# A change to a kernel

A Trainium2 kernel in Tile for eight cores. Each change is traced through the code before it is run; then its result is given, and at the end why.

## The inputs

From the reference program:

~~~python
kernel_name = 'mk_seq_postln_d1_jaxref_r8_8e675a'
~~~

The reference program's inputs, by name, type and shape, before any split over the cores:

~~~text
L0_attn_x: bfloat16 [4, 512, 256]
L0_attn_Wq: bfloat16 [256, 256]
L0_attn_bq: bfloat16 [256]
L0_attn_Wk: bfloat16 [256, 256]
L0_attn_bk: bfloat16 [256]
L0_attn_Wv: bfloat16 [256, 256]
L0_attn_bv: bfloat16 [256]
L0_attn_Wo: bfloat16 [256, 256]
L0_attn_bo: bfloat16 [256]
L0_ffn_w_gate: bfloat16 [256, 8]
L0_ffn_w_gate_up: bfloat16 [8, 256, 256]
L0_ffn_w_down: bfloat16 [8, 128, 256]
L0_ffn_w_sh_gate_up: bfloat16 [256, 1024]
L0_ffn_w_sh_down: bfloat16 [512, 256]
~~~

## The kernel

This version passes the check below.

~~~python
import numpy as np
import ml_dtypes
import concourse.bass as bass
import concourse.tile as tile
from concourse import mybir
from concourse.libnrt import PhysicalAddress
from concourse.replica_groups import get_dma_mask_from_physical, logical_to_physical_core_id
BF = mybir.dt.bfloat16
F32 = mybir.dt.float32
ACT = mybir.ActivationFunctionType
ALU = mybir.AluOpType
ENG = mybir.EngineType
def input_shard_spec():
    return {"L0_attn_x": (("core_a", "core_b"), None, None)}
def _constants(nc):
    bf = ml_dtypes.bfloat16
    blk = np.kron(np.eye(8), np.ones((16, 16))).astype(np.float32)
    mask = np.concatenate([blk, blk[:, ::16]], axis=1).astype(bf)
    dec = np.exp(-np.arange(512, dtype=np.float64) / 512.0)
    deck = dec.reshape(4, 128).T.astype(np.float32).copy()
    e = (1e-6 / dec).astype(np.float32)
    hi = e.astype(bf)
    mid = (e - hi.astype(np.float32)).astype(bf)
    lo = (e - hi.astype(np.float32) - mid.astype(np.float32)).astype(bf)
    return (
        nc.inline_tensor(mask, "c_mask"),
        nc.inline_tensor(deck, "c_deck"),
        nc.inline_tensor(np.stack([hi, mid, lo]), "c_eps3"),
    )
def kernel(tc: tile.TileContext, ins: dict, outs: list) -> None:
    nc = tc.nc
    out_rows = outs[0][:].flatten_outer_dims().rearrange("(r t p) f -> t p r f", r=8, t=2)
    x = ins["L0_attn_x"][:].flatten_outer_dims()
    c_mask, c_deck, c_eps3 = _constants(nc)
    with (
        tc.sbuf_pool(name="sb", bufs=1) as sb,
        tc.sbuf_pool(name="wk", bufs=3) as wk,
        tc.psum_pool(name="ps", bufs=2) as ps,
    ):
        order = tc.manual_schedule(engines={ENG.PE, ENG.Activation, ENG.DVE, ENG.Pool, ENG.SP})
        order.__enter__()
        def bank(tag, shape, dt=F32):
            return ps.tile(shape, dt, name="p_" + tag, tag=tag)
        z = sb.tile([128, 512], BF, name="z")
        nc.vector.memset(z[:], 0.0)
        scr = sb.tile([1, 8], F32, name="scr")
        nc.vector.memset(scr[:], 1.0)
        scr2 = sb.tile([1, 8], F32, name="scr2")
        ident = sb.tile([128, 128], BF, name="ident")
        nc.gpsimd.memset(ident[:], 0.0)
        nc.gpsimd.affine_select(
            out=ident[:], in_=ident[:], compare_op=ALU.not_equal, fill=1.0, base=0,
            pattern=[[-1, 128]], channel_multiplier=1,
        )
        ones = sb.tile([128, 128], BF, name="ones")
        nc.vector.memset(ones[:], 1.0)
        mhalf = sb.tile([128, 1], F32, name="mhalf")
        nc.vector.memset(mhalf[:], -0.5)
        eps5 = sb.tile([128, 1], F32, name="eps5")
        nc.vector.memset(eps5[:], 1e-5)
        vo = sb.tile([128, 4, 2, 136], BF, name="vo")
        nc.vector.memset(vo[:, :, :, 128:136], 1.0)
        x_sb = sb.tile([128, 4, 256], BF, name="x_sb")
        xr = x.rearrange("(t p) f -> p t f", p=128)
        w4 = [sb.tile([128, 2, 256], BF, name=f"w4_{i}") for i in range(4)]
        wsrc = [ins["L0_attn_" + n][:].rearrange("(b p) m -> p b m", p=128) for n in ("Wk", "Wv", "Wq", "Wo")]
        nc.sync.dma_start(out=x_sb[:, 0:2], in_=xr[:, 0:2])
        nc.scalar.dma_start(out=w4[0][:], in_=wsrc[0])
        nc.sync.dma_start(out=x_sb[:, 2:4], in_=xr[:, 2:4])
        nc.scalar.dma_start(out=w4[1][:], in_=wsrc[1])
        nc.scalar.activation(scr2[:], scr[:], ACT.Sqrt)
        own = nc.sync.snap((nc.sync.partition_id() % 2) * 256)
        xo = sb.tile([128, 2, 256], BF, name="xo")
        nc.sync.dma_start(out=xo[:], in_=x[bass.ds(own, 256)].rearrange("(t p) f -> p t f", p=128))
        for i in range(2, 4):
            nc.sync.dma_start(out=w4[i][:], in_=wsrc[i])
        brow = sb.tile([128, 2, 256], BF, name="brow")
        nc.vector.memset(brow[:], 0.0)
        eps3 = sb.tile([128, 256], BF, name="eps3")
        nc.vector.memset(eps3[:], 0.0)
        nc.sync.dma_start(out=eps3[0:3], in_=c_eps3[:, bass.ds(own, 256)])
        nc.gpsimd.dma_start(out=brow[0:1, 0], in_=ins["L0_attn_bk"][:].unsqueeze(0))
        deck = sb.tile([128, 4], F32, name="deck")
        nc.gpsimd.dma_start(out=deck[:], in_=c_deck[:])
        bvb = sb.tile([128, 256], BF, name="bvb")
        nc.gpsimd.dma_start(out=bvb[:], in_=ins["L0_attn_bv"][:].unsqueeze(0).to_broadcast([128, 256]))
        bqc = sb.tile([128, 2], BF, name="bqc")
        nc.gpsimd.dma_start(out=bqc[:], in_=ins["L0_attn_bq"][:].rearrange("(b p) -> p b", p=128))
        mask = sb.tile([128, 136], BF, name="mask")
        nc.gpsimd.dma_start(out=mask[:], in_=c_mask[:])
        nc.gpsimd.dma_start(out=brow[0:1, 1], in_=ins["L0_attn_bo"][:].unsqueeze(0))
        wg = sb.tile([128, 2, 8], BF, name="wg")
        nc.gpsimd.dma_start(out=wg[:], in_=ins["L0_ffn_w_gate"][:].rearrange("(k p) e -> p k e", p=128))
        wsgu = sb.tile([128, 2, 1024], BF, name="wsgu")
        nc.sync.dma_start(out=wsgu[:], in_=ins["L0_ffn_w_sh_gate_up"][:].rearrange("(k p) f -> p k f", p=128))
        wgu = [sb.tile([128, 2, 2, 256], BF, name=f"wgu{i}") for i in range(4)]
        wd = [sb.tile([128, 4, 256], BF, name=f"wd{i}") for i in range(2)]
        wsd = sb.tile([128, 4, 256], BF, name="wsd")
        def load_gu(i):
            nc.sync.dma_start(
                out=wgu[i][:],
                in_=ins["L0_ffn_w_gate_up"][2 * i : 2 * i + 2].rearrange("e (k p) f -> p e k f", p=128),
            )
        load_gu(0)
        load_gu(1)
        nc.sync.dma_start(out=wsd[:], in_=ins["L0_ffn_w_sh_down"][:].rearrange("(c p) h -> p c h", p=128))
        load_gu(2)
        load_gu(3)
        for i in range(2):
            nc.sync.dma_start(out=wd[i][:], in_=ins["L0_ffn_w_down"][4 * i : 4 * i + 4].rearrange("e p h -> p e h"))
        junk = bank("c", [128, 512])
        def spin(n, cols=512):
            for _ in range(n):
                nc.tensor.matmul(junk[:, 0:cols], z[:, 0:128], z[:, 0:cols], start=True, stop=True)
        y = [sb.tile([128, 256], BF, name=f"y{t}") for t in range(2)]
        every = [sb.tile([128, 8, 256], BF, name=f"every{t}") for t in range(2)]
        coll = tc.collective(
            replica_groups=[list(range(8))], shared_outs=[every[0][:], every[1][:]], sems=2
        )
        cc = coll.__enter__()
        def gather(t):
            for arm in tc.SwitchCoreId([ENG.Pool, ENG.SP], n=256):
                rank = arm.logical % 8
                first = arm.logical - rank
                def phys(r):
                    return logical_to_physical_core_id(first + r, arm.node_id_4, trn_type="TRN2")
                def mask_from(r):
                    return get_dma_mask_from_physical(phys(r), phys(0))
                if rank == 0:
                    if t == 0:
                        cc.wait_entry_barrier(synchronizes=[every[0][:]])
                    inc = sum(bin(mask_from(r)).count("1") for r in range(1, 8))
                    nc.sync.dma_start(out=out_rows[t][:, 0], in_=y[t][:])
                    cc.wait_inc(cc.sems[t], inc, acquire=[every[t][:]])
                    nc.sync.dma_start(out=out_rows[t][:, 1:8], in_=every[t][:, 1:8])
                else:
                    to = PhysicalAddress.from_phys(phys(0))
                    cc.remote_dma(
                        every[t][:, rank],
                        y[t][:],
                        remote_sem=cc.sems[t],
                        pid=to.pnc,
                        routing_id=to.rid,
                        dma_engine_mask=mask_from(rank),
                    )
        def transposes(p, blocks, plain=False):
            for j, s in enumerate(blocks):
                if plain:
                    nc.tensor.matmul(p[:, j * 128 : (j + 1) * 128], s, ident[:], start=True, stop=True)
                else:
                    nc.tensor.transpose(p[:, j * 128 : (j + 1) * 128], s, ident[:])
        xT = sb.tile([128, 2, 512], BF, name="xT")
        wT = [sb.tile([128, 2, 256], BF, name=f"wT{i}") for i in range(4)]
        spin(4)
        def both(dst, src):
            nc.vector.tensor_copy(dst[0], src[0])
            nc.scalar.copy(dst[1], src[1])
        def x_transpose(h):
            p = bank("g", [128, 2, 256])
            transposes(
                p[:].rearrange("p k n -> p (k n)"),
                [x_sb[:, 2 * h + t, k * 128 : (k + 1) * 128] for k in range(2) for t in range(2)], True,
            )
            both([xT[:, k, h * 256 : (h + 1) * 256] for k in range(2)], [p[:, k] for k in range(2)])
        def w_transpose(i, tag, copy, plain=False):
            p = bank(tag, [128, 2, 256], F32 if plain else BF)
            transposes(
                p[:].rearrange("p k n -> p (k n)"),
                [w4[i][:, b, k * 128 : (k + 1) * 128] for k in range(2) for b in range(2)], plain,
            )
            if copy == both:
                both([wT[i][:, k] for k in range(2)], [p[:, k] for k in range(2)])
            else:
                copy(wT[i][:], p[:])
        spin(1, 256)
        x_transpose(0)
        w_transpose(0, "u", both, True)
        x_transpose(1)
        w_transpose(1, "u", both, True)
        kk = sb.tile([128, 4, 256], BF, name="kk")
        def project_k(h):
            p = bank("g", [128, 2, 256])
            for j in range(2):
                t = 2 * h + j
                nc.tensor.matmul(p[:, j], ones[:], brow[:, 0], start=True, stop=False)
                for k in range(2):
                    nc.tensor.matmul(p[:, j], xT[:, k, t * 128 : (t + 1) * 128], wT[0][:, k], start=False, stop=k == 1)
            for j in range(2):
                t = 2 * h + j
                nc.scalar.activation(kk[:, t], p[:, j], ACT.Relu, scale=deck[:, t : t + 1])
        def project_v(h):
            p = bank("u", [128, 2, 256])
            for j in range(2):
                t = 2 * h + j
                for k in range(2):
                    nc.tensor.matmul(p[:, j], xT[:, k, t * 128 : (t + 1) * 128], wT[1][:, k], start=k == 0, stop=k == 1)
            for j in range(2):
                nc.vector.tensor_add(
                    vo[:, 2 * h + j, :, 0:128],
                    p[:, j].rearrange("p (b e) -> p b e", b=2),
                    bvb[:].rearrange("p (b e) -> p b e", b=2),
                )
        xoT = sb.tile([128, 2, 256], BF, name="xoT")
        qT = sb.tile([128, 2, 256], BF, name="qT")
        project_k(0)
        w_transpose(2, "acc", nc.vector.tensor_copy)
        project_v(0)
        project_k(1)
        p = bank("acc", [128, 512], BF)
        transposes(p, [xo[:, t, k * 128 : (k + 1) * 128] for k in range(2) for t in range(2)])
        nc.vector.tensor_copy(xoT[:], p[:].rearrange("p (k n) -> p k n", k=2))
        project_v(1)
        p = bank("c", [128, 2, 256])
        for b in range(2):
            for k in range(2):
                nc.tensor.matmul(
                    p[:, b], wT[2][:, k, b * 128 : (b + 1) * 128], xoT[:, k], start=k == 0, stop=k == 1
                )
        for b in range(2):
            nc.scalar.activation(qT[:, b], p[:, b], ACT.Relu, bias=bqc[:, b : b + 1])
        w_transpose(3, "acc", nc.scalar.copy, True)
        spin(1)
        kvm = sb.tile([128, 2, 136], BF, name="kvm")
        pkv = [bank("g", [128, 136]) for b in range(2)]
        for t in range(4):
            for b in range(2):
                nc.tensor.matmul(pkv[b][:], kk[:, t, b * 128 : (b + 1) * 128], vo[:, t, b], start=t == 0, stop=t == 3)
        for b in range(2):
            nc.vector.tensor_mul(kvm[:, b], pkv[b][:], mask[:])
        po = [ps.tile([128, 256], F32, name=f"po{t}", tag="acc") for t in range(2)]
        for t in range(2):
            nc.tensor.matmul(po[t][:], ones[:], brow[:, 1], start=True, stop=False)
            nc.tensor.matmul(po[t][:], ident[:], xo[:, t], start=False, stop=False)
        at = [wk.tile([128, 2, 128], BF, name="at") for t in range(2)]
        aT = [wk.tile([128, 2, 128], BF, name="aT") for t in range(2)]
        for t in range(2):
            p = bank("u", [128, 2, 136])
            for b in range(2):
                nc.tensor.matmul(
                    p[:, b], qT[:, b, t * 128 : (t + 1) * 128], kvm[:, b], start=True, stop=False,
                    skip_group_check=True,
                )
                nc.tensor.matmul(
                    p[:, b, 128:136], eps3[:, t * 128 : (t + 1) * 128], ones[:, 0:8],
                    start=False, stop=True, skip_group_check=True,
                )
            rz = wk.tile([128, 2, 8], F32, name="rz")
            nc.vector.reciprocal(rz[:], p[:, :, 128:136])
            nc.vector.tensor_mul(
                at[t][:].rearrange("p b (h e) -> p b h e", h=8),
                p[:, :, 0:128].rearrange("p b (h e) -> p b h e", h=8),
                rz[:].unsqueeze(3).to_broadcast([128, 2, 8, 16]),
            )
        spin(1)
        def attn_transpose(t):
            p = bank("g", [128, 256], BF)
            transposes(p, [at[t][:, b] for b in range(2)])
            nc.scalar.copy(aT[t][:], p[:].rearrange("p (b n) -> p b n", b=2))
        def project_out(t):
            for b in range(2):
                nc.tensor.matmul(po[t][:], aT[t][:, b], wT[3][:, b], start=False, stop=b == 1)
        attn_transpose(0)
        spin(1)
        project_out(0)
        attn_transpose(1)
        spin(1)
        project_out(1)
        x1 = [sb.tile([128, 256], BF, name=f"x1_{t}") for t in range(2)]
        def ln_stats(src):
            st = wk.tile([128, 6], F32, name="st")
            nc.vector.bn_stats(st[:], src)
            mv = wk.tile([128, 2], F32, name="mv")
            nc.vector.bn_aggr(mv[:], st[:])
            return mv
        def rstd_act(mv):
            sd = wk.tile([128, 1], F32, name="sd")
            nc.scalar.activation(sd[:], mv[:, 1:2], ACT.Sqrt, bias=eps5[:])
            rs = wk.tile([128, 1], F32, name="rs")
            nc.vector.reciprocal(rs[:], sd[:])
            return rs
        def rstd_pool(mv):
            rs = wk.tile([128, 1], F32, name="rs")
            nc.gpsimd.tensor_scalar_add(rs[:], mv[:, 1:2], 1e-5)
            nc.gpsimd.tensor_tensor(rs[:], rs[:], mhalf[:], ALU.pow)
            return rs
        def ln_apply(dst, src, mv, rs):
            nc.vector.tensor_scalar(dst, src, mv[:, 0:1], rs[:], ALU.subtract, ALU.mult)
        st = [wk.tile([128, 6], F32, name="st") for t in range(2)]
        mv = [wk.tile([128, 2], F32, name="mv") for t in range(2)]
        sd = [wk.tile([128, 1], F32, name="sd") for t in range(2)]
        rs = [wk.tile([128, 1], F32, name="rs") for t in range(2)]
        nc.vector.bn_stats(st[0][:], po[0][:])
        nc.vector.bn_aggr(mv[0][:], st[0][:])
        nc.scalar.activation(sd[0][:], mv[0][:, 1:2], ACT.Sqrt, bias=eps5[:])
        nc.vector.bn_stats(st[1][:], po[1][:])
        nc.vector.reciprocal(rs[0][:], sd[0][:])
        nc.vector.bn_aggr(mv[1][:], st[1][:])
        ln_apply(x1[0][:], po[0][:], mv[0], rs[0])
        nc.scalar.activation(sd[1][:], mv[1][:, 1:2], ACT.Sqrt, bias=eps5[:])
        nc.scalar.activation(scr2[:], scr[:], ACT.Silu)
        nc.vector.reciprocal(rs[1][:], sd[1][:])
        x1T = [sb.tile([128, 2, 128], BF, name=f"x1T{t}") for t in range(2)]
        comb = [sb.tile([128, 8], BF, name=f"comb{t}") for t in range(2)]
        pa = [None, None]
        def x1_transpose(t):
            p = bank("c", [128, 256], BF)
            transposes(p, [x1[t][:, k * 128 : (k + 1) * 128] for k in range(2)])
            nc.vector.tensor_copy(x1T[t][:], p[:].rearrange("p (k n) -> p k n", k=2))
        def router(t):
            pl = bank("c", [128, 8])
            for k in range(2):
                nc.tensor.matmul(pl[:], x1T[t][:, k], wg[:, k], start=k == 0, stop=k == 1)
            mx = wk.tile([128, 8], F32, name="mx")
            nc.vector.max(mx[:], pl[:])
            nb = wk.tile([128, 1], F32, name="nb")
            nc.vector.tensor_scalar(nb[:], mx[:, 0:1], mx[:, 1:2], -0.5, ALU.add, ALU.mult)
            th = wk.tile([128, 8], F32, name="th")
            nc.scalar.activation(th[:], pl[:], ACT.Tanh, bias=nb[:])
            nc.vector.tensor_scalar(th[:], th[:], 0.5, 0.5, ALU.mult, ALU.add)
            nc.vector.scalar_tensor_tensor(comb[t][:], pl[:], mx[:, 1:2], th[:], ALU.is_ge, ALU.mult)
        def weight(q, j, off, k):
            if q == 0:
                return wsgu[:, k, off * 512 + j * 128 : off * 512 + (j + 1) * 128]
            e = 4 * (q - 1) + j
            return wgu[e // 2][:, e % 2, k, off * 128 : (off + 1) * 128]
        def gates(t, q, off, js=range(4), tag=None):
            p = bank(tag or "gu"[off], [128, 4, 128])
            for j in js:
                for k in range(2):
                    nc.tensor.matmul(p[:, j], weight(q, j, off, k), x1T[t][:, k], start=k == 0, stop=k == 1)
            return p
        def gate_up(t, q):
            return gates(t, q, 0), gates(t, q, 1)
        def weights_of(t, q):
            pc = bank("c", [128, 4, 128])
            for j in range(4):
                e = 4 * (q - 1) + j
                nc.tensor.matmul(
                    pc[:, j], comb[t][:, e : e + 1].to_broadcast([128, 128]), ident[:], start=True, stop=True
                )
            cb = wk.tile([128, 4, 128], BF, name="cb")
            nc.scalar.copy(cb[:], pc[:])
            return cb
        def activate(pg, pu, cb=None):
            sg = wk.tile([128, 4, 128], BF, name="sg")
            nc.scalar.activation(sg[:], pg[:], ACT.Silu)
            if cb is not None:
                sc = wk.tile([128, 4, 128], BF, name="sc")
                nc.vector.tensor_mul(sc[:], sg[:], cb[:])
                sg = sc
            act = wk.tile([128, 4, 128], BF, name="act")
            nc.vector.tensor_mul(act[:], pu[:], sg[:])
            return act
        def activate_half(pg, pu, i):
            sg = wk.tile([128, 2, 128], BF, name="sgh")
            nc.scalar.activation(sg[:], pg[:, 2 * i : 2 * i + 2], ACT.Silu)
            act = wk.tile([128, 2, 128], BF, name="acth")
            nc.vector.tensor_mul(act[:], pu[:, 2 * i : 2 * i + 2], sg[:])
            return act
        def down(t, q, act, last=False):
            for j in range(4):
                w = wsd[:, j] if q == 0 else wd[q - 1][:, j]
                nc.tensor.matmul(
                    pa[t][:], act[:, j], w, start=False, stop=last and j == 3, skip_group_check=True
                )
        def residual(t):
            pa[t] = ps.tile([128, 256], F32, name=f"pa{t}", tag="acc")
            nc.tensor.matmul(pa[t][:], ident[:], x1[t][:], start=True, stop=False, skip_group_check=True)
        spin(4)
        x1_transpose(0)
        ln_apply(x1[1][:], po[1][:], mv[1], rs[1])
        router(0)
        g = gates(0, 0, 0)
        x1_transpose(1)
        u = gates(0, 0, 1)
        residual(0)
        a00 = activate(g, u)
        cb = weights_of(0, 1)
        router(1)
        gu = gate_up(0, 1)
        a01 = activate(*gu, cb)
        down(0, 0, a00)
        cb = weights_of(0, 2)
        gu = gate_up(0, 2)
        a02 = activate(*gu, cb)
        down(0, 1, a01)
        residual(1)
        cb = weights_of(1, 1)
        gu = gate_up(1, 1)
        a11 = activate(*gu, cb)
        down(0, 2, a02, last=True)
        cb = weights_of(1, 2)
        gu = gate_up(1, 2)
        mv = ln_stats(pa[0][:])
        rs = rstd_pool(mv)
        a12 = activate(*gu, cb)
        down(1, 1, a11)
        gh = [gates(1, 0, 0, range(2 * i, 2 * i + 2)) for i in range(2)]
        uh = [gates(1, 0, 1, range(2 * i, 2 * i + 2), "uc"[i]) for i in range(2)]
        halves = [activate_half(gh[i], uh[i], i) for i in range(2)]
        ln_apply(y[0][:], pa[0][:], mv, rs)
        gather(0)
        nc.scalar.activation(scr2[:], scr[:], ACT.Sqrt)
        down(1, 2, a12)
        for i in range(2):
            for j in range(2):
                nc.tensor.matmul(
                    pa[1][:], halves[i][:, j], wsd[:, 2 * i + j], start=False, stop=i + j == 2, skip_group_check=True
                )
        mv = ln_stats(pa[1][:])
        rs = rstd_act(mv)
        ln_apply(y[1][:], pa[1][:], mv, rs)
        gather(1)
        coll.__exit__(None, None, None)
        order.__exit__(None, None, None)
~~~

## The check

Each version is built for the chip and then run in the instruction-level simulator with its race detector on. The run must end, and the outputs must be finite and agree with the reference within bounds. A version can fail by a data race, a semaphore race, a deadlock, NaN or inf, wrong values, a read of memory that it has not written, or a refusal by the build. The simulator fills memory that was never written with NaN and refuses most reads of bytes that still belong to an earlier tile. Tile gives a tile its slot at its first write; tiles of one tag take their slots in the order in which the code first writes them, while other ready work may be reordered; a deadlock over slots is found when the kernel is built. The race detector takes semaphore waits and drains, with what follows from them, as order. Queue order serves between TensorE's matmuls and transposes, except in the row-tile case below; on another engine it does not order a compute instruction's write after an earlier compute instruction's read, whatever the distance. It also counts as data races, when nothing orders them, two engines on one PSUM bank and 32-partition quadrant, reads included; two matmuls from different row tiles of one tiling mode into one bank and quadrant; and two Pool instructions in which different Q7 cores both read or both write the same 16 partitions, the cores being counted from each operand's start partition. A wait on an engine's compute instruction covers its earlier compute instructions. Most reads of SBUF or PSUM bytes last written under another tensor's name are refused, padding included.

## Change 1, to the kernel above

~~~diff
--- before.py
+++ after.py
@@ -58,39 +58,43 @@
         nc.vector.memset(mhalf[:], -0.5)
         eps5 = sb.tile([128, 1], F32, name="eps5")
         nc.vector.memset(eps5[:], 1e-5)
-        vo = sb.tile([128, 4, 2, 136], BF, name="vo")
-        nc.vector.memset(vo[:, :, :, 128:136], 1.0)
         x_sb = sb.tile([128, 4, 256], BF, name="x_sb")
         xr = x.rearrange("(t p) f -> p t f", p=128)
         w4 = [sb.tile([128, 2, 256], BF, name=f"w4_{i}") for i in range(4)]
         wsrc = [ins["L0_attn_" + n][:].rearrange("(b p) m -> p b m", p=128) for n in ("Wk", "Wv", "Wq", "Wo")]
-        nc.sync.dma_start(out=x_sb[:, 0:2], in_=xr[:, 0:2])
-        nc.scalar.dma_start(out=w4[0][:], in_=wsrc[0])
-        nc.sync.dma_start(out=x_sb[:, 2:4], in_=xr[:, 2:4])
-        nc.scalar.dma_start(out=w4[1][:], in_=wsrc[1])
-        nc.scalar.activation(scr2[:], scr[:], ACT.Sqrt)
-        own = nc.sync.snap((nc.sync.partition_id() % 2) * 256)
-        xo = sb.tile([128, 2, 256], BF, name="xo")
-        nc.sync.dma_start(out=xo[:], in_=x[bass.ds(own, 256)].rearrange("(t p) f -> p t f", p=128))
-        for i in range(2, 4):
-            nc.sync.dma_start(out=w4[i][:], in_=wsrc[i])
         brow = sb.tile([128, 2, 256], BF, name="brow")
         nc.vector.memset(brow[:], 0.0)
         eps3 = sb.tile([128, 256], BF, name="eps3")
         nc.vector.memset(eps3[:], 0.0)
+        nc.sync.dma_start(out=x_sb[:, 0:2], in_=xr[:, 0:2])
+        nc.scalar.dma_start(out=w4[0][:], in_=wsrc[0])
+        nc.sync.dma_start(out=x_sb[:, 2:4], in_=xr[:, 2:4])
+        nc.scalar.dma_start(out=w4[2][:], in_=wsrc[2])
+        nc.scalar.activation(scr2[:], scr[:], ACT.Sqrt)
+        nc.sync.dma_start(out=brow[0:1, 0], in_=ins["L0_attn_bk"][:].unsqueeze(0))
+        own = nc.sync.snap((nc.sync.partition_id() % 2) * 256)
+        xo = sb.tile([128, 2, 256], BF, name="xo")
+        nc.sync.dma_start(out=xo[:], in_=x[bass.ds(own, 256)].rearrange("(t p) f -> p t f", p=128))
+        nc.sync.dma_start(out=w4[3][:], in_=wsrc[3])
         nc.sync.dma_start(out=eps3[0:3], in_=c_eps3[:, bass.ds(own, 256)])
-        nc.gpsimd.dma_start(out=brow[0:1, 0], in_=ins["L0_attn_bk"][:].unsqueeze(0))
+        nc.gpsimd.dma_start(out=w4[1][:], in_=wsrc[1])
         deck = sb.tile([128, 4], F32, name="deck")
         nc.gpsimd.dma_start(out=deck[:], in_=c_deck[:])
+        mask = sb.tile([128, 136], BF, name="mask")
+        nc.gpsimd.dma_start(out=mask[:], in_=c_mask[:])
         bvb = sb.tile([128, 256], BF, name="bvb")
         nc.gpsimd.dma_start(out=bvb[:], in_=ins["L0_attn_bv"][:].unsqueeze(0).to_broadcast([128, 256]))
-        bqc = sb.tile([128, 2], BF, name="bqc")
-        nc.gpsimd.dma_start(out=bqc[:], in_=ins["L0_attn_bq"][:].rearrange("(b p) -> p b", p=128))
-        mask = sb.tile([128, 136], BF, name="mask")
-        nc.gpsimd.dma_start(out=mask[:], in_=c_mask[:])
+        bqc = sb.tile([128, 2], F32, name="bqc")
+        bqh = sb.tile([128, 2], BF, name="bqh")
+        nc.gpsimd.dma_start(out=bqh[:], in_=ins["L0_attn_bq"][:].rearrange("(b p) -> p b", p=128))
         nc.gpsimd.dma_start(out=brow[0:1, 1], in_=ins["L0_attn_bo"][:].unsqueeze(0))
         wg = sb.tile([128, 2, 8], BF, name="wg")
         nc.gpsimd.dma_start(out=wg[:], in_=ins["L0_ffn_w_gate"][:].rearrange("(k p) e -> p k e", p=128))
+        bvm = sb.tile([128, 2, 128], BF, name="bvm")
+        nc.gpsimd.tensor_mul(
+            bvm[:], bvb[:].rearrange("p (b e) -> p b e", b=2), mask[:, 0:128].unsqueeze(1).to_broadcast([128, 2, 128])
+        )
+        nc.gpsimd.tensor_copy(bqc[:], bqh[:])
         wsgu = sb.tile([128, 2, 1024], BF, name="wsgu")
         nc.sync.dma_start(out=wsgu[:], in_=ins["L0_ffn_w_sh_gate_up"][:].rearrange("(k p) f -> p k f", p=128))
         wgu = [sb.tile([128, 2, 2, 256], BF, name=f"wgu{i}") for i in range(4)]
@@ -172,99 +176,125 @@
                 both([wT[i][:, k] for k in range(2)], [p[:, k] for k in range(2)])
             else:
                 copy(wT[i][:], p[:])
+        kk = sb.tile([128, 4, 256], BF, name="kk")
+        def bias_k():
+            p = bank("g", [128, 2, 256])
+            nc.tensor.matmul(
+                p[:], ones[:], brow[:, 0].unsqueeze(1).to_broadcast([128, 2, 256]),
+                start=True, stop=False, skip_group_check=True,
+            )
+            return p
+        def project_k(h, p):
+            for j in range(2):
+                t = 2 * h + j
+                for k in range(2):
+                    nc.tensor.matmul(
+                        p[:, j], xT[:, k, t * 128 : (t + 1) * 128], wT[0][:, k],
+                        start=False, stop=k == 1, skip_group_check=True,
+                    )
+            nc.vector.tensor_scalar(kk[:, 2 * h], p[:, 0], 0.0, deck[:, 2 * h : 2 * h + 1], ALU.max, ALU.mult)
+            nc.scalar.activation(kk[:, 2 * h + 1], p[:, 1], ACT.Relu, scale=deck[:, 2 * h + 1 : 2 * h + 2])
         spin(1, 256)
         x_transpose(0)
         w_transpose(0, "u", both, True)
         x_transpose(1)
-        w_transpose(1, "u", both, True)
-        kk = sb.tile([128, 4, 256], BF, name="kk")
-        def project_k(h):
-            p = bank("g", [128, 2, 256])
-            for j in range(2):
-                t = 2 * h + j
-                nc.tensor.matmul(p[:, j], ones[:], brow[:, 0], start=True, stop=False)
-                for k in range(2):
-                    nc.tensor.matmul(p[:, j], xT[:, k, t * 128 : (t + 1) * 128], wT[0][:, k], start=False, stop=k == 1)
-            for j in range(2):
-                t = 2 * h + j
-                nc.scalar.activation(kk[:, t], p[:, j], ACT.Relu, scale=deck[:, t : t + 1])
-        def project_v(h):
-            p = bank("u", [128, 2, 256])
-            for j in range(2):
-                t = 2 * h + j
-                for k in range(2):
-                    nc.tensor.matmul(p[:, j], xT[:, k, t * 128 : (t + 1) * 128], wT[1][:, k], start=k == 0, stop=k == 1)
-            for j in range(2):
-                nc.vector.tensor_add(
-                    vo[:, 2 * h + j, :, 0:128],
-                    p[:, j].rearrange("p (b e) -> p b e", b=2),
-                    bvb[:].rearrange("p (b e) -> p b e", b=2),
-                )
+        w_transpose(2, "u", both, True)
+        pk = [bias_k() for h in range(2)]
+        project_k(0, pk[0])
+        project_k(1, pk[1])
         xoT = sb.tile([128, 2, 256], BF, name="xoT")
         qT = sb.tile([128, 2, 256], BF, name="qT")
-        project_k(0)
-        w_transpose(2, "acc", nc.vector.tensor_copy)
-        project_v(0)
-        project_k(1)
-        p = bank("acc", [128, 512], BF)
+        gT = sb.tile([128, 2, 256], BF, name="gT")
+        pg = [ps.tile([128, 256], F32, name=f"pg{m}", tag="acc") for m in range(2)]
+        pc = bank("c", [128, 64])
+        ksum = pc[:, 0:16].rearrange("p (b h) -> p b h", b=2)
+        den = pc[:, 16:48].rearrange("p (t b h) -> p t b h", t=2, b=2)
+        def x_k(t):
+            for m in range(2):
+                nc.tensor.matmul(
+                    pg[m][:], x_sb[:, t, m * 128 : (m + 1) * 128], kk[:, t], start=t == 0, stop=t == 3
+                )
+        w_transpose(1, "u", nc.vector.tensor_copy)
+        x_k(0)
+        x_k(1)
+        p = bank("u", [128, 512], BF)
         transposes(p, [xo[:, t, k * 128 : (k + 1) * 128] for k in range(2) for t in range(2)])
-        nc.vector.tensor_copy(xoT[:], p[:].rearrange("p (k n) -> p k n", k=2))
-        project_v(1)
-        p = bank("c", [128, 2, 256])
+        nc.scalar.copy(xoT[:], p[:].rearrange("p (k n) -> p k n", k=2))
+        x_k(2)
+        x_k(3)
+        both([gT[:, m] for m in range(2)], [pg[m][:] for m in range(2)])
+        for b in range(2):
+            for t in range(4):
+                nc.tensor.matmul(
+                    ksum[:, b], kk[:, t, b * 128 : (b + 1) * 128], ones[:, 0:8], start=t == 0, stop=t == 3
+                )
+        kz = sb.tile([128, 2, 8], BF, name="kz")
+        nc.vector.tensor_mul(kz[:], ksum, mask[:, 128:136].unsqueeze(1).to_broadcast([128, 2, 8]))
+        ks = sb.tile([128, 2], F32, name="ks")
+        nc.vector.tensor_copy(ks[:], ksum[:, :, 0])
+        bvk = sb.tile([128, 2, 128], BF, name="bvk")
+        for b in range(2):
+            nc.gpsimd.tensor_scalar_mul(bvk[:, b], bvm[:, b], ks[:, b : b + 1])
+        p = bank("g", [128, 2, 256])
         for b in range(2):
             for k in range(2):
                 nc.tensor.matmul(
                     p[:, b], wT[2][:, k, b * 128 : (b + 1) * 128], xoT[:, k], start=k == 0, stop=k == 1
                 )
+        nc.scalar.activation(qT[:, 0], p[:, 0], ACT.Relu, bias=bqh[:, 0:1])
+        nc.vector.tensor_scalar(qT[:, 1], p[:, 1], bqc[:, 1:2], 0.0, ALU.add, ALU.max)
+        kvm = sb.tile([128, 2, 128], BF, name="kvm")
+        p = bank("g", [128, 2, 128])
         for b in range(2):
-            nc.scalar.activation(qT[:, b], p[:, b], ACT.Relu, bias=bqc[:, b : b + 1])
-        w_transpose(3, "acc", nc.scalar.copy, True)
-        spin(1)
-        kvm = sb.tile([128, 2, 136], BF, name="kvm")
-        pkv = [bank("g", [128, 136]) for b in range(2)]
-        for t in range(4):
+            for m in range(2):
+                nc.tensor.matmul(
+                    p[:, b], gT[:, m, b * 128 : (b + 1) * 128], wT[1][:, m, b * 128 : (b + 1) * 128],
+                    start=m == 0, stop=m == 1,
+                )
+        nc.vector.tensor_mul(kvm[:], p[:], mask[:, 0:128].unsqueeze(1).to_broadcast([128, 2, 128]))
+        for t in range(2):
             for b in range(2):
-                nc.tensor.matmul(pkv[b][:], kk[:, t, b * 128 : (b + 1) * 128], vo[:, t, b], start=t == 0, stop=t == 3)
-        for b in range(2):
-            nc.vector.tensor_mul(kvm[:, b], pkv[b][:], mask[:])
+                nc.tensor.matmul(
+                    den[:, t, b], qT[:, b, t * 128 : (t + 1) * 128], kz[:, b], start=True, stop=False
+                )
+                nc.tensor.matmul(
+                    den[:, t, b], eps3[:, t * 128 : (t + 1) * 128], ones[:, 0:8], start=False, stop=True
+                )
+        rz = sb.tile([128, 2, 2, 8], BF, name="rz")
+        with nc.allow_low_precision(reason="rounded like the matmul operands"):
+            nc.vector.reciprocal(rz[:], den)
+        w_transpose(3, "u", nc.scalar.copy, True)
+        pz = bank("u", [128, 2, 256])
+        for t in range(2):
+            for b in range(2):
+                nc.tensor.matmul(
+                    pz[:, b, t * 128 : (t + 1) * 128],
+                    rz[:, t, b].unsqueeze(2).to_broadcast([128, 8, 16]), ident[:], start=True, stop=True,
+                )
+        zb = sb.tile([128, 2, 256], BF, name="zb")
+        nc.scalar.copy(zb[:], pz[:])
+        pn = []
+        for t in range(2):
+            p = bank("g", [128, 2, 128])
+            for b in range(2):
+                for i, w in enumerate((bvk, kvm)):
+                    nc.tensor.matmul(
+                        p[:, b], w[:, b], qT[:, b, t * 128 : (t + 1) * 128], start=i == 0, stop=i == 1
+                    )
+            pn.append(p)
         po = [ps.tile([128, 256], F32, name=f"po{t}", tag="acc") for t in range(2)]
         for t in range(2):
             nc.tensor.matmul(po[t][:], ones[:], brow[:, 1], start=True, stop=False)
             nc.tensor.matmul(po[t][:], ident[:], xo[:, t], start=False, stop=False)
-        at = [wk.tile([128, 2, 128], BF, name="at") for t in range(2)]
         aT = [wk.tile([128, 2, 128], BF, name="aT") for t in range(2)]
         for t in range(2):
-            p = bank("u", [128, 2, 136])
-            for b in range(2):
-                nc.tensor.matmul(
-                    p[:, b], qT[:, b, t * 128 : (t + 1) * 128], kvm[:, b], start=True, stop=False,
-                    skip_group_check=True,
-                )
-                nc.tensor.matmul(
-                    p[:, b, 128:136], eps3[:, t * 128 : (t + 1) * 128], ones[:, 0:8],
-                    start=False, stop=True, skip_group_check=True,
-                )
-            rz = wk.tile([128, 2, 8], F32, name="rz")
-            nc.vector.reciprocal(rz[:], p[:, :, 128:136])
-            nc.vector.tensor_mul(
-                at[t][:].rearrange("p b (h e) -> p b h e", h=8),
-                p[:, :, 0:128].rearrange("p b (h e) -> p b h e", h=8),
-                rz[:].unsqueeze(3).to_broadcast([128, 2, 8, 16]),
-            )
-        spin(1)
-        def attn_transpose(t):
-            p = bank("g", [128, 256], BF)
-            transposes(p, [at[t][:, b] for b in range(2)])
-            nc.scalar.copy(aT[t][:], p[:].rearrange("p (b n) -> p b n", b=2))
+            nc.vector.tensor_mul(aT[t][:], pn[t][:], zb[:, :, t * 128 : (t + 1) * 128])
         def project_out(t):
             for b in range(2):
                 nc.tensor.matmul(po[t][:], aT[t][:, b], wT[3][:, b], start=False, stop=b == 1)
-        attn_transpose(0)
-        spin(1)
         project_out(0)
-        attn_transpose(1)
-        spin(1)
         project_out(1)
+        spin(2)
         x1 = [sb.tile([128, 256], BF, name=f"x1_{t}") for t in range(2)]
         def ln_stats(src):
             st = wk.tile([128, 6], F32, name="st")
@@ -285,20 +315,12 @@
             return rs
         def ln_apply(dst, src, mv, rs):
             nc.vector.tensor_scalar(dst, src, mv[:, 0:1], rs[:], ALU.subtract, ALU.mult)
-        st = [wk.tile([128, 6], F32, name="st") for t in range(2)]
-        mv = [wk.tile([128, 2], F32, name="mv") for t in range(2)]
-        sd = [wk.tile([128, 1], F32, name="sd") for t in range(2)]
-        rs = [wk.tile([128, 1], F32, name="rs") for t in range(2)]
-        nc.vector.bn_stats(st[0][:], po[0][:])
-        nc.vector.bn_aggr(mv[0][:], st[0][:])
-        nc.scalar.activation(sd[0][:], mv[0][:, 1:2], ACT.Sqrt, bias=eps5[:])
-        nc.vector.bn_stats(st[1][:], po[1][:])
-        nc.vector.reciprocal(rs[0][:], sd[0][:])
-        nc.vector.bn_aggr(mv[1][:], st[1][:])
-        ln_apply(x1[0][:], po[0][:], mv[0], rs[0])
-        nc.scalar.activation(sd[1][:], mv[1][:, 1:2], ACT.Sqrt, bias=eps5[:])
+        mv = ln_stats(po[0][:])
+        rs = rstd_act(mv)
         nc.scalar.activation(scr2[:], scr[:], ACT.Silu)
-        nc.vector.reciprocal(rs[1][:], sd[1][:])
+        ln_apply(x1[0][:], po[0][:], mv, rs)
+        mv1 = ln_stats(po[1][:])
+        rs1 = rstd_pool(mv1)
         x1T = [sb.tile([128, 2, 128], BF, name=f"x1T{t}") for t in range(2)]
         comb = [sb.tile([128, 8], BF, name=f"comb{t}") for t in range(2)]
         pa = [None, None]
@@ -366,16 +388,16 @@
         def residual(t):
             pa[t] = ps.tile([128, 256], F32, name=f"pa{t}", tag="acc")
             nc.tensor.matmul(pa[t][:], ident[:], x1[t][:], start=True, stop=False, skip_group_check=True)
-        spin(4)
+        spin(3)
         x1_transpose(0)
-        ln_apply(x1[1][:], po[1][:], mv[1], rs[1])
         router(0)
         g = gates(0, 0, 0)
-        x1_transpose(1)
         u = gates(0, 0, 1)
         residual(0)
         a00 = activate(g, u)
         cb = weights_of(0, 1)
+        ln_apply(x1[1][:], po[1][:], mv1, rs1)
+        x1_transpose(1)
         router(1)
         gu = gate_up(0, 1)
         a01 = activate(*gu, cb)
~~~

### Trace

1. The hunks in order.
 - Setup: `vo` is removed, and the `brow` and `eps3` memsets move before the loads. `w4[2]` goes to the scalar queue, `w4[1]` to gpsimd, `brow[0:1, 0]` to sync.
 - `bqc` becomes F32, copied from a new `bqh`; Pool computes a new `bvm`.
 - Projections: `bias_k` and a new `project_k` use tag g. `project_v` goes away.
 - Attention: `pg` (acc), `pc` with `ksum` and `den` (c), `gT`, `kz`, `ks`, `bvk`, `rz`, `pz` (u), `zb`, `pn` (g).
 - Layer norm: lists are replaced by `ln_stats`, with `rstd_pool` for tile 1.
 - Tail: `spin(3)`, and `ln_apply(x1[1])` with `x1_transpose(1)` move after `weights_of(0, 1)`.

2. First writers. `brow` is zeroed whole by DVE, then row 0 of each half is filled by DMA; Tile sees the overlap and makes each DMA wait. `eps3` is the same, with rows 0 to 2 filled. `w4[0..3]` each have exactly one load: scalar 0 and 2, gpsimd 1, sync 3. `bqh` is loaded whole, and `bqc` is copied from it on Pool. `bvm` reads `bvb` and `mask`, both loaded above it. Nothing is read unwritten.

3. Pool legality. `tensor_mul`, `tensor_copy` and `tensor_scalar_mul` on Pool touch only `bvb`, `mask`, `bqh`, `bvm`, `ks` and `bvk`, all SBUF. `ks` is copied out of PSUM by DVE first. Every operand starts at partition 0 over 128 partitions, so each Q7 core serves its own 16 partitions in all of them.

4. `bias_k`. Output `[128, 2, 256]` F32 is 512 columns, 2048 bytes: one bank. `start=True` once writes all columns with the bias row (ones times a `brow` that is zero but for row 0). The four following matmuls per bank, `p[:, 0]` then `p[:, 1]` with k = 0, 1, all have `start=False`, so they add where the bit is set. No second clear falls in this bank. The sum is right.

5. Can DVE and ACT collide in `project_k`? DVE reads `p[:, 0]` and ACT reads `p[:, 1]` of one bank. The Trainium skill's PSUM page counts even read against read as a collision. Tile adds a dependency between two engines on one bank of a tensor, so the two are ordered. The same holds for the two halves of `qT` and for the `both` calls. The `gT` copies use two separate banks.

6. Slots of tag g: x_transpose 0, x_transpose 1, pk0, pk1, q's `p`, kvm's `p`, pn0, pn1. pk0 and pk1 take the slots of the x transposes, whose copies precede them. q's `p` needs pk0 read, already issued. kvm's `p` needs pk1. pn0 needs the two `qT` operations, pn1 the `kvm` multiply; both are written earlier in the code. Only two are ever live.

7. Tag u: w0, w2, w1, xo, w3, `pz`, each copied out before the second next. Tag acc: pg0, pg1, po0, po1, pa0, pa1. po0 follows the `gT` copies. pa0 needs po0 free: its last reader is `ln_apply(x1[0]...)`, before `residual(0)`. pa1 needs po1: its last reader is now `ln_apply(x1[1]...)`, before `router(1)` and hence before `residual(1)`. This closes.

8. Tag c: `junk` holds one slot until `spin(3)`. `pc` holds the other until `reciprocal(rz[:], den)`. The next c tile is that of `x1_transpose(0)`, after both. In the tail up to `router(1)`: x1T0, pl0, pc(0,1), x1T1, pl1, each with its readers issued before the next but one. PE's wait in `x1_transpose(1)` is for DVE's `ln_apply`. DVE in front of it has `activate(g, u)`, which needs `gates(0,0,*)`, earlier on PE. No cycle appears.

9. Accumulation bits in `pc`. For b = 0, t = 0 clears and t = 1..3 add; b = 1 clears the bits again, but b = 0 is complete and its data stays. Each `den[:, t, b]` is a start matmul followed at once by its closing one: t=0,b=0 at columns 16..23, and the last, t=1,b=1, at 40..47. No open partial is cleared. The `den` writes need `kz`, which reads `ksum`, and Tile orders the `ks` read by bank too.

10. Does the algebra hold? `pg[m]` is x^T k, with tokens contracted over t = 0..3 in natural order: `x_sb[:, t]` matches `kk[:, t]`. `kvm` block b is sum over m of `gT[:, m, b]`^T `wT[1][:, m, b]`, that is k^T x Wv^T, masked per head. The missing bias term is ksum[p]·bv[e]·mask[p, e], which is `bvk`. Their sum is the old k^T(v).

11. Orientation. `pn` is [e, s] with `kvm[:, b]` stationary and `qT` moving, so it equals the old transposed numerator. `pz[:, b, ...]` with stationary `rz[:, t, b]` repeated 16 times and `ident` moving gives rz[s, e // 16] in [e, s]. The mask gives partition p head p // 16, the same grouping. `aT[t]` multiplies `pn[t]` by `zb[:, :, t * 128 : ...]`, shapes [128, 2, 128] on both sides.

12. Denominator: `ksum` repeats one value over 8 columns, `kz` masks it, and `qT` contracts it. The eps product contracts three nonzero rows for the matching tokens. It is the old column 128:136 apart from bf16 rounding of the sum. Positive and finite as before.

13. Rounding. `gT`, `rz`, `zb`, `kz` and `bvk` are bf16, each about 2^-9 relative, in place of the rounding of v and `at`. The residual and layer norm follow. A router choice close to a tie could flip, a small risk that code alone cannot size.

14. Operand forms. The stationary `[128, 8, 16]` pattern has steps 1 and 0 and 128 columns in total. Whether the builder takes a 3-D stationary operand is the least certain point; partitions still come from dim 0, and nothing printed forbids it. `tensor_scalar` mixes an immediate and an F32 pointer scalar, which is legal. The DVE multiplies of `pn`, `p` and `ksum` each have one PSUM input. The low-precision `reciprocal` is inside `allow_low_precision`.

15. Layer norm: `mv`, `rs` and `st` have three slots; `mv1` and `rs1` are second of their tags and read before the fourth is written. `rstd_pool` reads SBUF only, and its add and in-place `pow` keep each core on its own partitions.

16. Forecast: no fault is met. The riskiest new access is the shared `pc` bank with its repeated clears, closed by every group ending before the next `start=True`. Left over are rounding and the 3-D stationary operand.

Verdict before the run: it passes the check (chance of passing: 85 in 100).

### Result

The version was refused by the build.

~~~text
AssertionError: matmul: the stationary operand (lhsT) lowers to [[32, 128], [1, 8], [0, 16]], which must be a [K, M] pattern with exactly one free dimension (got 3 dims including the partition dim); slice or rearrange lhsT so its free dims merge (the compiler back end: "RHS AP can only have one free dimension")
~~~

## Trying a fix

The build refuses a stationary operand with two free dimensions. Step 14 left this form open. The change's `rz[:, t, b].unsqueeze(2).to_broadcast([128, 8, 16])` gives the message's numbers: partition step 32 from 2 * 2 * 8 elements, eight heads at step 1, then sixteen repeats at step 0. Steps 1 and 0 cannot merge into one step. `weights_of` is legal because it repeats a single column, one dimension of step 0. A repair can store 128 real columns per (t, b), with each head's value in 16 neighbours. The DVE reciprocal can write them itself: columns 16 to 47 of `pc` hold t, b, h in that order, so 32 values repeated 16 times fill 512 columns, and block 2 * t + b is a plain slice. The other stationary operands are plain slices or one broadcast column.

~~~diff
--- before.py
+++ after.py
@@ -261,7 +261,10 @@
                     den[:, t, b], eps3[:, t * 128 : (t + 1) * 128], ones[:, 0:8], start=False, stop=True
                 )
-        rz = sb.tile([128, 2, 2, 8], BF, name="rz")
+        rz = sb.tile([128, 512], BF, name="rz")
         with nc.allow_low_precision(reason="rounded like the matmul operands"):
-            nc.vector.reciprocal(rz[:], den)
+            nc.vector.reciprocal(
+                rz[:].rearrange("p (g e) -> p g e", g=32),
+                pc[:, 16:48].unsqueeze(2).to_broadcast([128, 32, 16]),
+            )
         w_transpose(3, "u", nc.scalar.copy, True)
         pz = bank("u", [128, 2, 256])
@@ -270,5 +273,5 @@
                 nc.tensor.matmul(
                     pz[:, b, t * 128 : (t + 1) * 128],
-                    rz[:, t, b].unsqueeze(2).to_broadcast([128, 8, 16]), ident[:], start=True, stop=True,
+                    rz[:, (2 * t + b) * 128 : (2 * t + b + 1) * 128], ident[:], start=True, stop=True,
                 )
         zb = sb.tile([128, 2, 256], BF, name="zb")
~~~

Each stationary operand is now [128, 128] with one free dimension of step 1, and holds the same bf16 values as the repeated view. `rz` grows from 64 to 1024 bytes per partition, which is small here. The reciprocal still reads one PSUM bank and stays the last reader of `pc`, so no slot order changes. What remains is a second refusal hidden by this one, such as the repeated moving operand of `bias_k`, and the rounding. Chance of passing: 84 in 100.

The patched version passed the check.

The build accepts the patched version and its results agree with the reference, so the patch cures the fault for the check; it was not run on a chip. It adds no wait or instruction. It gives up the compact `rz`: DVE now writes 512 elements per partition instead of 32. The second refusal that the forecast feared, at the repeated moving operand of `bias_k`, did not come.

## Why change 1 failed

The rule comes from the message: a stationary operand must have exactly one free dimension once its free dimensions are merged. Two of them merge only if the outer step equals the inner step times the inner count. A repeat inside a stepped run fails that. Before the change `rz` was repeated only as an input of the DVE `tensor_mul` that wrote `at[t]`, so its broadcast never reached the stationary side of a matmul.

On a chip. The build refuses this version, so no program exists and nothing reaches a chip.

The trace in hindsight. Step 14 reached the right line and read the pattern correctly: "The stationary `[128, 8, 16]` pattern has steps 1 and 0 and 128 columns in total." It then let it go with "nothing printed forbids it", which rests on the absence of a rule. It did not test whether the two dimensions merge. The kernel offered a contrast in `comb[t][:, e : e + 1].to_broadcast([128, 128])` of `weights_of`. That shows a step of 0 accepted alone, so the new feature was the second free dimension.

Step 16 called the repeated clears in `pc` the riskiest new access; the patched version keeps them and passes. Step 3 holds that every operand starts at partition 0, though its list of what the Pool operations touch leaves out `bqc`, an SBUF tile that `tensor_copy` writes. Steps 12 and 13 count the bf16 rounding of the key sum in `kz` as new. The old `kvm` was a BF tile whose columns 128:136 held the same masked sum, so that rounding was already there. Step 13 also counts a rounding in `zb`, whose values are already bf16 when they leave the product of `rz` with `ident`, and counts the rounding of `at` as gone, though `aT[t]` still rounds the same quotient to bf16. None of these slips bears on the refusal.

To carry over. When a change gives a matmul a broadcast or rearranged stationary operand, write out its step and count pairs and check that the free dimensions merge into one; a repeat inside a stepped run (step 1, then step 0) does not.
